# A change to a kernel

A Trainium2 kernel in raw Bass. Each change is traced through the code before it is run; then its result is given, and at the end why.

## The inputs

The reference program's inputs, by name, type and shape:

~~~text
x: float32 [1, 128, 256, 256]
L0_conv_nonbatched_bias: float32 [1, 8, 256, 256]
L0_conv_Wq: float32 [256, 256]
L0_conv_Wk: float32 [256, 256]
L0_conv_Wv: float32 [256, 256]
L0_conv_Wg: float32 [256, 256]
L0_conv_gating_bias: float32 [256]
L0_conv_Wo: float32 [256, 256]
L0_conv_bo: float32 [256]
L1_conv_mask: float32 [1, 128, 256]
L1_conv_nonbatched_bias: float32 [1, 8, 256, 256]
L1_conv_w_qkv: float32 [768, 256]
L1_conv_w_gate: float32 [256, 256]
L1_conv_gating_bias: float32 [256]
L1_conv_w_o: float32 [256, 256]
L1_conv_b_o: float32 [256]
~~~

## The kernel

This version passes the check below. Parts that the changes do not touch are left out, as marked.

~~~python
import itertools
import concourse.bass as bass
import concourse.mybir as mybir
from contextlib import ExitStack
ROWS, TOK, CH, HEADS, HC = 128, 256, 256, 8, 32
P = 128
CT = CH // P
TT = TOK // P
HG = HEADS // 4
GROUP = 8
W_SCALE = 256.0
GATED_SCALE = 16.0
V_SCALE = GATED_SCALE / 2
SCALING = HC ** -0.5
# ... lines 15 to 17 left out
MAX_K = (96, 98)
EXP_K = 100
GN_EPS = 1e-5
# ... lines 21 to 26 stand in the diff
def place(h):
    return h % 4 * HG + h // 4
class Row:
    def __init__(self, layer, turns, off, unroll=UNROLL):
        self.layer, self.turns, self.off, self.unroll = layer, turns, off, unroll
    def plus(self, n):
        return Row(self.layer, self.turns, self.off + n, self.unroll)
    def active(self):
        return not isinstance(self.turns, int) or 0 <= self.off < ROWS
    def last(self):
# ... lines 37 to 45 left out
    def count(self, per_row, c):
        return self.turns * (self.unroll * per_row) + ((self.off + self.layer * ROWS) * per_row + c)
    def lap(self, n, per_lap, c):
        return self.turns * (self.unroll // n * per_lap) + ((self.off + self.layer * ROWS) // n * per_lap + c)
def slots(engine, layer, body, unroll=UNROLL):
# ... lines 51 to 57 left out
def last_rows(layer):
    return [Row(layer, 0, ROWS - 6 + n) for n in range(6)]
def wait(engine, sem, value, passed=None):
    if isinstance(value, int) and value <= 0:
        return
    engine.wait_ge(sem, value)
    if passed is not None and not isinstance(value, int):
        engine.sem_inc(passed, 1)
def build(nc, a, out):
    f32, f16 = mybir.dt.float32, mybir.dt.float16
    AXIS = mybir.AxisListType
# ... lines 69 to 74 left out
    with ctx:
        def sb(name, shape, dt):
            return ctx.enter_context(nc.sbuf_tensor(name, shape, dt))
        def sem(name):
            return ctx.enter_context(nc.semaphore(name))
        bias_q = sb("bias_q", [P, HEADS, TT, TOK], f32)
        bias_k = sb("bias_k", [P, HEADS, TT, TOK], f32)
        w_hi = [[sb(f"w_hi{l}{m}", [P, CT, CH], f16) for m in "qkvg"] for l in range(2)]
# ... lines 83 to 85 left out
        out_bias = sb("out_bias", [P, 2, CT], f32)
        gate_bias = sb("gate_bias", [P, 2, CT], f32)
# ... lines 88 to 100 stand in the diff
        layer_sum = sb("layer_sum", [P, CT], f32)
# ... lines 102 to 107 stand in the diff
        rstd = sb("rstd", [P, CT], f32)
        shift_x = sb("shift_x", [P, CT], f32)
        x_in = sb("x_in", [P, 2, CT, TOK], f32)
# ... lines 111 to 117 left out
        v_sb = sb("v_sb", [P, 4, TT, CH], f32)
        gate_tanh = sb("gate_tanh", [P, 4, HG, TOK], f32)
        row_max = sb("row_max", [P, 2, HEADS * TT], f32)
        coarse = sb("coarse", [HEADS * TT, 2, P], f16)
        fine = sb("fine", [HEADS * TT, 2, P], f16)
# ... lines 123 to 129 stand in the diff
        gated_hi = sb("gated_hi", [P, 2, HG, TOK], f16)
        gated_lo = sb("gated_lo", [P, 2, HG, TOK], f16)
        attn = sb("attn", [P, 2, CT, TOK], f32)
# ... lines 133 to 136 left out
        x_stat = [t.rearrange("p h t k -> p (h t k)").rearrange("p (i c t) -> p i c t", i=2, c=CT)[:, i]
# ... lines 138 to 140 left out
        max_bank = [bank(f"max_bank{i}") for i in range(2)]
        exp_bank = [bank(f"exp_bank{i}") for i in range(2)]
        pa, pb = bank("proj_a"), bank("proj_b")
        av_bank, den_bank = bank("av_bank"), bank("den_bank")
        shift_ps = pb[0:HEADS * TT, 0, 0:P]
        sp_passed, pool_passed, act_passed, dve_passed = (sem(f"{e}_passed") for e in ("sp", "pool", "act", "dve"))
        const_in, w_in, mask_in = sem("const_in"), sem("w_in"), sem("mask_in")
        bias_q_in, bias_k_in = sem("bias_q_in"), sem("bias_k_in")
# ... lines 149 to 154 stand in the diff
        mask_step = sem("mask_step")
        norm_v, norm_c, norm_avg, norm_std = sem("norm_v"), sem("norm_c"), sem("norm_avg"), sem("norm_std")
        x_loaded = [sem(f"x_loaded{i}") for i in range(2)]
        x_norm_ready, x_hi_ready, x_lo_ready = sem("x_norm_ready"), sem("x_hi_ready"), sem("x_lo_ready")
        q_psum, k_psum, g_psum, v_psum = sem("q_psum"), sem("k_psum"), sem("g_psum"), sem("v_psum")
        qk_psum = [q_psum, k_psum]
        qk_hi_ready = [sem("q_hi_ready"), sem("k_hi_ready")]
        qk_f32_ready = [sem("q_f32_ready"), sem("k_f32_ready")]
        qk_lo_ready = [sem("q_lo_ready"), sem("k_lo_ready")]
        stack_in = [sem(f"stack_in{i}") for i in range(4)]
        STACK_INC = [6 * 16, 8 * 16]
        v_ready, gate_ready = sem("v_ready"), sem("gate_ready")
        max_psum, max_done = sem("max_psum"), sem("max_done")
        coarse_ready, fine_ready = sem("coarse_ready"), sem("fine_ready")
        shift_psum = sem("shift_psum")
        shift_in = [sem(f"shift_in{i}") for i in range(4)]
        SHIFT_INC = [2 * 16, 3 * 16]
        exp_psum, logits_ready = sem("exp_psum"), sem("logits_ready")
        probs_ready, sum_ready = sem("probs_ready"), sem("sum_ready")
        av_psum, den_psum = sem("av_psum"), sem("den_psum")
        avg_ready, den_left = sem("avg_ready"), sem("den_left")
        recip_part_ready, recip_ready = sem("recip_part_ready"), sem("recip_ready")
        gated_ready, out_psum = sem("gated_ready"), sem("out_psum")
        gated_hi_ready, gated_lo_ready = sem("gated_hi_ready"), sem("gated_lo_ready")
        res_in = [sem(f"res_in{i}") for i in range(4)]
        out_left = sem("out_left")
        y_ready, stats_ready, centre_ready = sem("y_ready"), sem("stats_ready"), sem("centre_ready")
        y_out = [sem(f"y_out{i}") for i in range(4)]
# ... lines 183 to 191 left out
        def channel_major(x, first, n):
            return x.rearrange("(c p) t -> p c t", p=P)[:, :, bass.ds(first, n)]
# ... lines 194 to 202 stand in the diff
                sp.dma_start(x_stat[i], channel_major(a["xT"], i * STAT_TOK, STAT_TOK)).then_inc(stat_in[i], 16)
            for l in range(2):
# ... lines 205 to 211 left out
            sp.dma_start(ident[:, :], a["ident"]).then_inc(const_in, 16)
            for i, n in enumerate(("L0_conv_gating_bias", "L1_conv_gating_bias")):
# ... lines 214 to 228 stand in the diff
            sp.wait_ge(mask_out, 16)
            sp.wait_ge(stack_init, 64)
            def load_bias_q(l):
                if l:
                    sp.wait_ge(max_done, 8 * ROWS)
                sp.dma_start(bias_q[:, :, :, :], a["bias_q"][l]).then_inc(bias_q_in, 16)
            def load_bias_k(l):
# ... lines 236 to 242 stand in the diff
                wait(sp, coarse_ready, r.count(1, 1), sp_passed)
                if r.layer == 1:
                    sp.dma_start(stack[0][MASK_ROW:MASK_ROW + 2, i], a["k_rows"][0:2]).then_inc(shift_in[i], 16)
                sp.dma_start(stack[0][MASK_ROW + 2:MASK_ROW + 3, i], coarse[:, b]).then_inc(shift_in[i], 16)
                wait(sp, fine_ready, r.count(1, 1), sp_passed)
                sp.dma_start(stack[0][MASK_ROW + 3:MASK_ROW + 4, i], fine[:, b]).then_inc(shift_in[i], 16)
            def slot(s):
                l = s.layer
                if s.active():
                    i = s.ring(4)
                    wait(sp, exp_psum, s.plus(-4).count(8, 8), sp_passed)
# ... lines 254 to 260 left out
                if s.active():
                    i, b = s.ring(4), s.ring(2)
                    for m, part, ready, where in ((0, qk_hi, qk_hi_ready, (0, 1)), (1, qk_hi, qk_hi_ready, (0, 2)),
                                                  (0, qk_lo, qk_lo_ready, (2,)), (1, qk_lo, qk_lo_ready, (1,))):
                        wait(sp, ready[m], s.count(1, 1), sp_passed)
                        for w in where:
                            sp.dma_start(stack[m][HC * w:HC * (w + 1), i], part[m][:, b]).then_inc(stack_in[i], 16)
# ... lines 268 to 271 left out
            def drain(l):
                _, _, _, _, r126, r127 = last_rows(l)
                send_shift(r126)
                if l == 0:
                    sp.wait_ge(x_norm_ready, ROWS)
                    for i in range(2):
                        sp.wait_ge(y_out[i], 16 * (ROWS // 4 - 2))
                        sp.dma_start(x_in[:, i], channel_major(x1, i * TOK, TOK)).then_inc(x_loaded[i], 16)
                send_shift(r127)
                if l == 0:
                    sp.wait_ge(logits_ready, 8 * (ROWS - 1) + 1)
# ... lines 283 to 287 left out
            for i in range(4):
                sp.wait_ge(y_out[i], 16 * (ROWS // 2))
        @block.gpsimd
        def _(pool):
            scaled = itertools.count(1)
            def low_weights(stage, hi, lo):
# ... lines 294 to 304 stand in the diff
                    low_weights(w_stage[:, l, m], w_hi[l][m], w_lo[l][m])
            for l in range(2):
# ... lines 307 to 309 left out
            pool.tensor_scalar(half_gate_bias[:, :, :], gate_bias[:, :, :], 0.5, 1.0, ALU.mult, ALU.mult
                               ).then_inc(gate_bias_ready, 1)
            def slot(s):
# ... lines 313 to 324 left out
                if r.active():
# ... lines 326 to 329 left out
                    wait(pool, x_hi_ready, r.count(1, 1), pool_passed)
                    pool.tensor_tensor(x_lo[:, i], x_norm[:, i], x_hi[:, i], ALU.subtract).then_inc(x_lo_ready, 1)
                if s.plus(-5).active():
                    residual(s.plus(-5))
            def normalise(r):
                wait(pool, avg_ready, r.count(1, 1))
                wait(pool, recip_ready, r.count(1, 1), pool_passed)
                pool.tensor_tensor(gated[:, r.ring(2)].rearrange("p g t -> p (g t)"),
                                   avg[:, :, :].rearrange("p g t -> p (g t)"),
                                   recip[:, :], ALU.mult).then_inc(gated_ready, 1)
            def low_gated(r):
                b = r.ring(2)
                wait(pool, out_psum, r.plus(-2).count(1, 1))
                wait(pool, gated_hi_ready, r.count(1, 1), pool_passed)
                pool.tensor_tensor(gated_lo[:, b], gated[:, b], gated_hi[:, b], ALU.subtract
                                   ).then_inc(gated_lo_ready, 1)
            def residual(r):
                i = r.ring(4)
                wait(pool, res_in[i], r.lap(4, 16, 16))
                wait(pool, out_left, r.count(1, 1), pool_passed)
                pool.tensor_tensor(y[:, i], y[:, i], attn[:, r.ring(2)], ALU.add).then_inc(y_ready, 1)
            def drain(l):
                _, r123, r124, r125, r126, _ = last_rows(l)
# ... lines 353 to 364 stand in the diff
                normalise(r126)
                low_gated(r126)
                residual(r125)
                residual(r126)
                pool.sem_inc(sum_ready, 2)
            def low_half(r, m):
                b = r.ring(2)
                wait(pool, qk_f32_ready[m], r.count(1, 1), pool_passed)
                wait(pool, qk_hi_ready[m], r.count(1, 1), pool_passed)
                q = r.plus(-2)
                wait(pool, stack_in[q.ring(4)], stack_full(q), pool_passed)
                pool.tensor_tensor(qk_lo[m][:, b], qk_f32[m][:, b], qk_hi[m][:, b], ALU.subtract
# ... lines 377 to 383 stand in the diff
                slots(pool, l, slot)
# ... lines 385 to 390 stand in the diff
                    act.activation(w_hi[l][m][:, :, :], w_stage[:, l, m], ACT.Copy, scale=W_SCALE
                                   ).then_inc(w_hi_ready, 1)
# ... lines 393 to 395 left out
            def exponentials(r, g, tiles):
                l, i = r.layer, r.ring(2)
                if 0 in tiles:
                    wait(act, logits_ready, r.count(8, 4 * g + 4), act_passed)
                for t in tiles:
                    pr = probs[:, i, 4 * g:4 * (g + 1), t, :]
                    if l:
                        act.activation(pr, pr, ACT.Exp, bias=mask_bias[:, bass.ds(r.index(), 1), t]
                                       ).then_inc(probs_ready, 1)
                    else:
                        act.activation(pr, pr, ACT.Exp).then_inc(probs_ready, 1)
# ... lines 407 to 420 left out
            def high_gated(r):
                if r.active():
# ... lines 423 to 425 left out
                    act.activation(gated_hi[:, b], gated[:, b], ACT.Copy).then_inc(gated_hi_ready, 1)
# ... lines 427 to 431 left out
            def load_residual(r):
                i = r.ring(4)
                wait(act, y_out[i], r.plus(-4).lap(4, 16, 16), act_passed)
                if r.layer == 0:
                    wait(act, stats_ready, r.plus(-4).count(1, 1), act_passed)
                act.dma_start(y[:, i], channel_major(src[r.layer], r.index() * TOK, TOK)).then_inc(res_in[i], 16)
            def store(r):
                i = r.ring(4)
                wait(act, y_ready, r.count(1, 1), act_passed)
                act.dma_start(channel_major(dst[r.layer], r.index() * TOK, TOK), y[:, i]).then_inc(y_out[i], 16)
            def squares(r):
                if r.layer == 0:
                    if r.off == 0 and isinstance(r.turns, int):
                        act.wait_ge(centre_ready, 2)
                    wait(act, y_ready, r.count(1, 1))
                    for c in range(CT):
                        op = act.activation(attn[:, r.ring(2), c], y[:, r.ring(4), c], ACT.Square, bias=neg_centre[:, c:c + 1],
                                            accum_out=row_square[:, c, bass.ds(r.index(), 1)])
                    op.then_inc(stats_ready, 1)
            def add_out_bias(r):
                l, i = r.layer, r.ring(2)
                act.wait_ge(out_psum, r.count(1, 1))
                wait(act, y_ready, r.plus(-2).count(1, 1))
                if l == 0:
                    wait(act, stats_ready, r.plus(-2).count(1, 1))
                else:
                    act.wait_ge(stats_ready, ROWS)
                for c in range(CT):
                    kept = {"accum_out": row_sum[:, c, bass.ds(r.index(), 1)]} if l == 0 else {}
                    op = act.activation(attn[:, i, c], pa[:, c, :], ACT.Identity, bias=out_bias[:, l, c:c + 1],
                                        scale=1.0 / (W_SCALE * GATED_SCALE), **kept)
                op.then_inc(out_left, 1)
            def slot(s):
# ... lines 465 to 476 left out
                if r.active() and s.active():
                    i = r.ring(2)
                    wait(act, x_norm_ready, r.plus(-2).count(1, 1), act_passed)
                    act.dma_start(x_in[:, i], channel_major(src[l], r.index() * TOK, TOK)).then_inc(x_loaded[i], 16)
# ... lines 481 to 483 left out
                if r.active():
                    i = r.ring(2)
                    if r.off == 0 and isinstance(r.turns, int):
                        act.wait_ge(norm_v, 6 * (l + 1))
                        act.wait_ge(w_lo_ready, 10)
                    wait(act, x_lo_ready, r.plus(-2).count(1, 1))
                    act.wait_ge(x_loaded[i], r.lap(2, 16, 16))
                    for c in range(CT):
                        op = act.activation(x_norm[:, i, c], x_in[:, i, c], ACT.Identity,
                                            bias=shift_x[:, c:c + 1], scale=rstd[:, c:c + 1])
                    op.then_inc(x_norm_ready, 1)
                if s.active():
                    act.wait_ge(v_psum, s.count(1, 1))
                    wait(act, av_psum, s.plus(-4).count(2, 2))
                    act.activation(v_sb[:, s.ring(4)], pa[:, :, :], ACT.Copy, scale=V_SCALE / W_SCALE).then_inc(v_ready, 1)
# ... lines 499 to 511 left out
                if r.active():
                    i = r.ring(2)
                    act.wait_ge(x_norm_ready, r.count(1, 1))
# ... lines 515 to 520 stand in the diff
                    act.wait_ge(g_psum, s.count(1, 1))
                    wait(act, avg_ready, s.plus(-4).count(1, 1))
                    for g in range(HG):
                        op = act.activation(gate_tanh[:, s.ring(4), g], pb[:, g, :], ACT.Tanh,
                                            bias=half_gate_bias[:, l, g:g + 1], scale=0.5 / W_SCALE)
# ... lines 526 to 528 left out
                if l == 1 and isinstance(s.turns, int) and s.off == 1:
                    for i in range(4):
                        act.wait_ge(y_out[i], 16 * (ROWS // 4))
                    act.wait_ge(stats_ready, ROWS)
            def drain(l):
                r122, r123, r124, r125, r126, r127 = last_rows(l)
                coarse_shift(r126)
                exponentials(r125, 0, [0, 1])
                load_residual(r123)
                high_gated(r123)
                store(r122)
# ... lines 540 to 557 stand in the diff
                squares(r124)
                high_gated(r126)
                add_out_bias(r125)
                high_gated(r127)
                store(r125)
                add_out_bias(r126)
                squares(r125)
                add_out_bias(r127)
                store(r126)
# ... lines 567 to 578 stand in the diff
                slots(act, l, slot)
                drain(l)
# ... lines 581 to 596 stand in the diff
            op.then_inc(mask_step, 1)
            dve.wait_ge(mask_step, 1)
            dve.tensor_scalar(mask_pc[:, 0, :], mask_row[:, :], 1.0 / COARSE, None, ALU.mult).then_inc(mask_step, 1)
            dve.wait_ge(mask_step, 2)
            dve.scalar_tensor_tensor(out=mask_row[:, :], in0=mask_pc[:, 0, :], scalar=-COARSE, in1=mask_row[:, :],
# ... lines 602 to 631 stand in the diff
                    dve.wait_ge(centre_ready, 1)
                    dve.tensor_scalar(neg_centre[:, :], centre[:, :], -1.0, None, ALU.mult).then_inc(centre_ready, 1)
                dve.wait_ge(norm_avg, 2 * l + 1)
                dve.tensor_tensor(centred[:, :], pa[:, 0, 0:CT], mean_var[:, :, 0], ALU.subtract).then_inc(norm_v, 1)
                dve.tensor_scalar(neg_mean[:, :], pa[:, 0, 0:CT], -1.0, None, ALU.mult)
# ... lines 637 to 643 stand in the diff
                dve.reciprocal(rstd[:, :], std[:, :]).then_inc(norm_v, 1)
                dve.wait_ge(norm_v, 6 * l + 5)
                dve.tensor_tensor(shift_x[:, :], neg_mean[:, :], rstd[:, :], ALU.mult).then_inc(norm_v, 1)
            def maxima(r, h):
                i = r.ring(2)
                if h == 0 and isinstance(r.turns, int) and r.off == 0:
                    dve.wait_ge(bias_q_in, 16 * (r.layer + 1))
                wait(dve, max_psum, r.count(8, h + 1), dve_passed)
                for t in range(TT):
                    op = dve.tensor_tensor_reduce(out=max_bank[h % 2][:, t, :], in0=max_bank[h % 2][:, t, :],
                                                  in1=bias_q[:, h, t, :], scale=1.0 / FINE, scalar=-3.0e38,
                                                  op0=ALU.add, op1=ALU.max, accum_out=row_max[:, i, TT * place(h) + t:TT * place(h) + t + 1])
                op.then_inc(max_done, 1)
            def logits(r, h):
                if h == 0 and isinstance(r.turns, int) and r.off == 0:
# ... lines 659 to 665 stand in the diff
                i = r.ring(2)
                dve.wait_ge(coarse_ready, r.count(1, 1))
                dve.scalar_tensor_tensor(out=fine[:, i], in0=coarse[:, i], scalar=COARSE / FINE, in1=shift_ps,
                                         op0=ALU.mult, op1=ALU.add).then_inc(fine_ready, 1)
            def gated_average(r, av):
                dve.wait_ge(av_psum, r.count(2, 2))
                wait(dve, gated_ready, r.plus(-1).count(1, 1))
                dve.scalar_tensor_tensor(out=avg[:, :, :], in0=gate_tanh[:, r.ring_slice(4)].rearrange(
# ... lines 674 to 684 stand in the diff
                wait(dve, gated_ready, r.plus(-1).count(1, 1))
                dve.transpose(recip[:, :].rearrange("p (b o) -> p b o", o=HC),
                              recip_part[:, :].unsqueeze(2).broadcast_to([P, HG * TOK // HC, HC])
                              ).then_inc(recip_ready, 1)
            def last_gated(r):
# ... lines 690 to 692 left out
                dve.tensor_tensor(gated[:, b].rearrange("p g t -> p (g t)"), avg[:, :, :].rearrange("p g t -> p (g t)"),
                                  recip[:, :], ALU.mult).then_inc(gated_ready, 1)
# ... lines 695 to 697 left out
                dve.tensor_tensor(gated_lo[:, b], gated[:, b], gated_hi[:, b], ALU.subtract).then_inc(gated_lo_ready, 1)
            def last_residual(r):
# ... lines 700 to 702 left out
                dve.wait_ge(out_left, r.count(1, 1))
                dve.tensor_tensor(y[:, i], y[:, i], attn[:, r.ring(2)], ALU.add).then_inc(y_ready, 1)
# ... lines 705 to 723 left out
            def drain(l):
                _, _, r124, r125, r126, r127 = last_rows(l)
# ... lines 726 to 757 left out
                last_gated(r127)
                last_residual(r127)
            for l in range(2):
                normalisation(l)
                slots(dve, l, slot, 2)
                drain(l)
# ... lines 764 to 776 stand in the diff
                        lhs, rhs = w[l][m][:, c, cut], x[:, b, c, :]
                    op = pe.matmul(ps[:, tile, :], lhs, rhs, start=(n == 0), stop=(n == len(terms) - 1))
                if last is not None:
                    op.then_inc(last, 1)
            def logits(r, h, of_max):
                i = r.ring(4)
                q, k = stack[0][:, i, place(h)], stack[1][:, i, place(h)]
                if of_max:
                    wait(pe, max_done, r.count(8, h - 1))
                    n, bank_, done = MAX_K[r.layer], max_bank[h % 2], max_psum
                    for t in range(TT):
                        op = pe.matmul(bank_[:, t, :], q[0:n, t * P:(t + 1) * P], k[0:n, :], start=True, stop=True)
                else:
                    wait(pe, logits_ready, r.count(8, h - 1))
                    n, bank_, done = EXP_K, exp_bank[h % 2], exp_psum
                    for t in range(TT):
                        op = pe.matmul(bank_[:, t, :], k[0:n, t * P:(t + 1) * P], q[0:n, :], start=True, stop=True)
                op.then_inc(done, 1)
            def average_group(r, g, bank_):
                pe.wait_ge(probs_ready, r.count(4, 2 * g + 2))
                for t in range(TT):
                    for j in range(4):
                        h = 4 * g + j
                        op = pe.matmul(bank_[HC * j:HC * (j + 1), g, :], v_sb[:, r.ring(4), t, HC * h:HC * (h + 1)],
                                       probs[:, r.ring(2), h, t, :], start=(t == 0), stop=(t == TT - 1))
                op.then_inc(av_psum, 1)
# ... lines 803 to 811 stand in the diff
                for g in range(HG):
                    average_group(r, g, av_bank)
                wait(pe, den_left, r.plus(-1).count(1, 1))
                for g in range(HG):
                    pe.wait_ge(sum_ready, r.count(2, g + 1))
                    denominators(r, g, den_bank, [probs_sum[:, g]])
# ... lines 818 to 839 left out
            def slot(s):
                for step in range(8):
# ... lines 842 to 848 left out
                    r = s.plus(-3 if step < 8 - EXP_LAG else -2)
                    if r.active():
                        if h == 0:
                            pe.wait_ge(shift_in[r.ring(4)], shift_full(r))
                        logits(r, h, False)
                    if step == 1 and s.active():
# ... lines 855 to 861 stand in the diff
                        wait(pe, gate_ready, s.plus(-1).count(1, 1))
# ... lines 863 to 865 left out
                    if step == 3 and s.active():
# ... lines 867 to 875 left out
                    if step == 6 and r.active():
                        pe.wait_ge(v_ready, s.count(1, 1))
# ... lines 878 to 881 left out
                    if step == 7 and r.active():
                        average(r)
# ... lines 884 to 889 stand in the diff
                    pe.wait_ge(v_ready, (l + 1) * ROWS)
                    wait(pe, out_left, r.plus(-1).count(1, 1))
                    pe.wait_ge(gated_lo_ready, r.count(1, 1))
# ... lines 893 to 918 stand in the diff
                drain_output(r126)
                drain_output(r127)
            for l in range(2):
                pe.wait_ge(norm_v, 6 * l + 1)
# ... lines 923 to 928 stand in the diff
    import numpy as np
# ... lines 930 to 933 left out
    x = np.ascontiguousarray(get("x")[0].transpose(2, 0, 1).reshape(CH, ROWS * TOK))
# ... lines 935 to 939 left out
    bias = np.stack([get("L0_conv_nonbatched_bias")[0], get("L1_conv_nonbatched_bias")[0]])
# ... lines 941 to 968 left out
~~~

## The check

Each version is built for the chip and then run in the instruction-level simulator with its race detector on. The run must end, and the outputs must be finite and agree with the reference within bounds. A version can fail by a data race, a semaphore race, a deadlock, NaN or inf, wrong values, a read of memory that it has not written, or a refusal by the build. The simulator fills memory that was never written with NaN and refuses most reads of bytes that still belong to an earlier tile.

## Change 1, to the kernel above

~~~diff
--- before.py
+++ after.py
@@ -21,6 +21,7 @@
 STAT_TOK = 1024
 STAT_LOADS = ROWS * TOK // STAT_TOK
 STAT_BUFS = 4
+STAT_TURNS = STAT_LOADS // STAT_BUFS
 EXP_LAG = 4
 UNROLL = 4
 FIRST_LOOP, LAST_LOOP = 8, 124
@@ -88,13 +89,22 @@
         half_gate_bias = sb("half_gate_bias", [P, 2, CT], f32)
         group_avg = sb("group_avg", [P, P], f32)
         ident = sb("ident", [P, P], f32)
-        ones = sb("ones", [P, HC], f32)
+        head_ones = sb("head_ones", [P, HG, HC], f32)
         mask_bias = sb("mask_bias", [P, ROWS, TT], f32)
         mask_row = sb("mask_row", [P, TOK], f32)
         mask_pc = sb("mask_pc", [P, 2, TOK], f16)
-        stats = sb("stats", [P, CT, ROWS * TOK // 512, 6], f32)
+        stats = sb("stats", [P, CT, STAT_TURNS * (STAT_BUFS - 1) * (STAT_TOK // 512), 6], f32)
         row_sum = sb("row_sum", [P, CT, ROWS], f32)
         row_square = sb("row_square", [P, CT, ROWS], f32)
+        part_sum = sb("part_sum", [P, CT, STAT_TURNS], f32)
+        part_square = sb("part_square", [P, CT, STAT_TURNS], f32)
+        start_mv = sb("start_mv", [P, CT, 2], f32)
+        neg_start = sb("neg_start", [P, CT], f32)
+        act_mv = sb("act_mv", [P, CT, 2], f32)
+        early_mv = sb("early_mv", [P, CT, 2], f32)
+        late_mv = sb("late_mv", [P, CT, 2], f32)
+        both_mv = sb("both_mv", [P, CT, 2], f32)
+        delta = sb("delta", [P, CT, 2], f32)
         mean_x = sb("mean_x", [P, CT], f32)
         centre = sb("centre", [P, CT], f32)
         neg_centre = sb("neg_centre", [P, CT], f32)
@@ -102,6 +112,7 @@
         layer_square = sb("layer_square", [P, CT], f32)
         mean_var = sb("mean_var", [P, CT, 2], f32)
         centred = sb("centred", [P, CT], f32)
+        offset = sb("offset", [P, CT], f32)
         spread = sb("spread", [P, CT], f32)
         neg_mean = sb("neg_mean", [P, CT], f32)
         std = sb("std", [P, CT], f32)
@@ -123,7 +134,7 @@
         probs = sb("probs", [P, 2, HEADS, TT, TOK], f32)
         probs_sum = sb("probs_sum", [P, HG, 4, TOK], f32)
         avg = sb("avg", [P, HG, TOK], f32)
-        den_turned = sb("den_turned", [P, HG * TOK], f32)
+        den_turned = sb("den_turned", [P, TOK], f32)
         recip_part = sb("recip_part", [P, HG * TOK // HC], f32)
         recip = sb("recip", [P, HG * TOK], f32)
         gated = sb("gated", [P, 2, HG, TOK], f32)
@@ -149,6 +160,7 @@
         w_out_in = sem("w_out_in")
         stack_init, mask_out = sem("stack_init"), sem("mask_out")
         stat_in = [sem(f"stat_in{i}") for i in range(STAT_BUFS)]
+        act_stat, start_ready, mix, stat_tail = sem("act_stat"), sem("start_ready"), sem("mix"), sem("stat_tail")
         stat_used, w_hi_ready, w_lo_ready = sem("stat_used"), sem("w_hi_ready"), sem("w_lo_ready")
         w_scaled = sem("w_scaled")
         zeroed, mask_fine_ready, gate_bias_ready = sem("zeroed"), sem("mask_fine_ready"), sem("gate_bias_ready")
@@ -194,9 +206,14 @@
         block = ctx.enter_context(nc.Block())
         @block.sync
         def _(sp):
+            def stat_free(c, i):
+                if i == 0:
+                    wait(sp, act_stat, 4 * c, sp_passed)
+                else:
+                    wait(sp, stat_used, 3 * c + (i - 3), sp_passed)
             def load_stat(c):
                 for i in range(STAT_BUFS):
-                    wait(sp, stat_used, STAT_BUFS * c + (i + 1 - STAT_BUFS), sp_passed)
+                    stat_free(c, i)
                     sp.dma_start(x_stat[i], channel_major(a["xT"], c * (STAT_BUFS * STAT_TOK) + i * STAT_TOK, STAT_TOK)
                                  ).then_inc(stat_in[i], 16)
             for i in range(STAT_BUFS):
@@ -214,15 +231,20 @@
                 sp.dma_start(gate_bias[:, i, :], a[n]).then_inc(const_in, 16)
             for i, n in enumerate(("L0_conv_bo", "L1_conv_b_o")):
                 sp.dma_start(out_bias[:, i, :], a[n]).then_inc(const_in, 16)
-            with sp.Fori(1, 3) as c:
+            with sp.Fori(1, STAT_TURNS - 1) as c:
                 load_stat(c)
-            sp.wait_ge(zeroed, 3)
+            c = STAT_TURNS - 1
+            for i in range(STAT_BUFS):
+                stat_free(c, i)
+                first, part = (c * STAT_BUFS + i) * STAT_TOK, STAT_TOK // (2 if i == STAT_BUFS - 1 else 1)
+                for n in range(0, STAT_TOK, part):
+                    sp.dma_start(x_stat[i][:, :, n:n + part], channel_major(a["xT"], first + n, part)
+                                 ).then_inc(stat_tail if n else stat_in[i], 16)
+            for i in range(2):
+                sp.dma_start(x_in[:, i], channel_major(a["xT"], i * TOK, TOK)).then_inc(x_loaded[i], 16)
+            sp.wait_ge(zeroed, 5)
             for i in range(4):
                 sp.dma_start(stack[1][MASK_ROW:MASK_ROW + 4, i], a["k_rows"]).then_inc(stack_init, 16)
-            for i in range(2):
-                sp.dma_start(x_in[:, i], channel_major(a["xT"], i * TOK, TOK)).then_inc(x_loaded[i], 16)
-            with sp.Fori(3, STAT_LOADS // STAT_BUFS) as c:
-                load_stat(c)
             sp.wait_ge(mask_step, 3)
             sp.dma_start(mask_dram.rearrange("b r t -> b (r t)"), mask_pc[:, :, :].rearrange("p r t -> p (r t)")
                          ).then_inc(mask_out, 16)
@@ -236,7 +258,8 @@
                 if l:
                     sp.wait_ge(logits_ready, 8 * ROWS)
                 else:
-                    sp.wait_ge(stat_used, STAT_LOADS)
+                    sp.wait_ge(stat_used, STAT_LOADS // STAT_BUFS * (STAT_BUFS - 1))
+                    sp.wait_ge(act_stat, 4 * STAT_TURNS)
                 sp.dma_start(bias_k[:, :, :, :], a["bias_k"][l]).then_inc(bias_k_in, 16)
             def send_shift(r):
                 i, b = r.ring(4), r.ring(2)
@@ -294,11 +317,15 @@
                 pool.tensor_scalar(stage, stage, W_SCALE, 1.0, ALU.mult, ALU.mult).then_inc(w_scaled, 1)
                 pool.wait_ge(w_scaled, next(scaled))
                 pool.tensor_tensor(lo[:, :, :], stage, hi[:, :, :], ALU.subtract).then_inc(w_lo_ready, 1)
-            pool.memset(ones[:, :], 1.0).then_inc(zeroed, 1)
+            pool.memset(head_ones[:, :, :], 0.0).then_inc(zeroed, 1)
+            pool.wait_ge(zeroed, 1)
+            for g in range(HG):
+                pool.memset(head_ones[:, g, g:g + 1], 1.0).then_inc(zeroed, 1)
+                pool.wait_ge(zeroed, g + 2)
             for m in range(2):
-                pool.wait_ge(zeroed, m + 1)
+                pool.wait_ge(zeroed, m + 3)
                 pool.memset(stack[m][MASK_ROW:P, :, :, :], 0.0).then_inc(zeroed, 1)
-            pool.wait_ge(zeroed, 3)
+            pool.wait_ge(zeroed, 5)
             for l in range(2):
                 for m in range(4):
                     pool.wait_ge(w_hi_ready, 4 * l + m + 1)
@@ -353,12 +380,12 @@
                 normalise(r123)
                 key_sum(r125, 0)
                 low_gated(r123)
+                key_sum(r125, 1)
                 residual(r123)
-                key_sum(r125, 1)
+                normalise(r124)
+                low_gated(r124)
                 key_sum(r126, 0)
-                normalise(r124)
                 key_sum(r126, 1)
-                low_gated(r124)
                 residual(r124)
                 normalise(r125)
                 low_gated(r125)
@@ -377,7 +404,7 @@
                                    ).then_inc(qk_lo_ready[m], 1)
             def key_sum(r, g):
                 wait(pool, probs_ready, r.count(4, 2 * g + 2), pool_passed)
-                wait(pool, den_psum, r.plus(-1).count(2, g + 1), pool_passed)
+                wait(pool, den_psum, r.plus(-1).count(1, 1), pool_passed)
                 pr = probs[:, r.ring(2), 4 * g:4 * (g + 1)]
                 pool.tensor_tensor(probs_sum[:, g], pr[:, :, 0, :], pr[:, :, 1, :], ALU.add).then_inc(sum_ready, 1)
             for l in range(2):
@@ -385,6 +412,18 @@
                 drain(l)
         @block.scalar
         def _(act):
+            scratch = [t.rearrange("p i c t -> p (i c t)") for t in (attn, y, gated, v_sb)]
+            def part_statistics(c, first):
+                act.wait_ge(stat_in[0], c * 16 + 16)
+                for k in range(4):
+                    ct, out_ = k % 2, scratch[k][:, 0:STAT_TOK]
+                    if not first:
+                        act.wait_ge(act_stat, c * 4 + (k - 3))
+                    acc = (part_sum if k < 2 else part_square)[:, ct, bass.ds(c, 1)]
+                    act.activation(out_, x_stat[0][:, ct], ACT.Identity if k < 2 else ACT.Square,
+                                   bias=neg_start[:, ct:ct + 1], accum_out=acc).then_inc(act_stat, 1)
+            act.wait_ge(start_ready, 2)
+            part_statistics(0, True)
             act.wait_ge(w_in, 16 * 8)
             for l in range(2):
                 for m in range(4):
@@ -515,6 +554,8 @@
                     wait(act, g_psum, r.plus(-2).count(1, 1))
                     wait(act, v_psum, r.plus(-2).count(1, 1))
                     act.activation(x_hi[:, i], x_norm[:, i], ACT.Copy).then_inc(x_hi_ready, 1)
+                    if r.off == 0 and isinstance(r.turns, int):
+                        act.preload_act_table_set("exp_and_others")
                 if s.active():
                     if s.off == 0 and isinstance(s.turns, int) and l == 0:
                         act.wait_ge(gate_bias_ready, 1)
@@ -540,18 +581,18 @@
                 squares(r122)
                 load_residual(r124)
                 coarse_shift(r127)
-                add_out_bias(r123)
                 load_residual(r125)
                 exponentials(r125, 1, [0, 1])
+                add_out_bias(r123)
+                exponentials(r126, 0, [0, 1])
                 store(r123)
                 squares(r123)
-                exponentials(r126, 0, [0, 1])
                 load_residual(r126)
                 exponentials(r126, 1, [0, 1])
                 high_gated(r124)
                 load_residual(r127)
+                add_out_bias(r124)
                 exponentials(r127, 0, [0, 1])
-                add_out_bias(r124)
                 exponentials(r127, 1, [0, 1])
                 store(r124)
                 high_gated(r125)
@@ -567,12 +608,13 @@
                 squares(r126)
                 store(r127)
                 squares(r127)
+            with act.Fori(1, STAT_TURNS) as c:
+                part_statistics(c, False)
             for l in range(2):
                 act.preload_act_table_set("sqrt_and_others")
                 act.wait_ge(norm_avg, 2 * l + 2)
                 act.wait_ge(norm_v, 6 * l + 4)
                 act.activation(std[:, :], spread[:, :], ACT.Sqrt).then_inc(norm_std, 1)
-                act.preload_act_table_set("exp_and_others")
                 if l:
                     for i in range(4):
                         act.wait_ge(y_out[i], 16 * (ROWS // 4 - 1))
@@ -581,16 +623,43 @@
         @block.vector
         def _(dve):
             n = STAT_TOK // 512
-            def statistics(c):
-                for i in range(STAT_BUFS):
-                    dve.wait_ge(stat_in[i], c * 16 + 16)
-                    for ct in range(CT):
-                        for t in range(n):
-                            op = dve.bn_stats(stats[:, ct, bass.ds(c * (STAT_BUFS * n) + (i * n + t), 1), :],
-                                              x_stat[i][:, ct, t * 512:(t + 1) * 512])
-                    op.then_inc(stat_used, 1)
-            with dve.Fori(0, 3) as c:
-                statistics(c)
+            def statistics(c, i):
+                dve.wait_ge(stat_in[i], c * 16 + 16)
+                for ct in range(CT):
+                    for t in range(n):
+                        op = dve.bn_stats(stats[:, ct, bass.ds(c * (3 * n) + ((i - 1) * n + t), 1), :],
+                                          x_stat[i][:, ct, t * 512:(t + 1) * 512])
+                op.then_inc(stat_used, 1)
+            def aggregate(mv, first, last):
+                for ct in range(CT):
+                    op = dve.bn_aggr(mv[:, ct, :], stats[:, ct, first:last, :].rearrange("p a b -> p (a b)"))
+                return op
+            mixed = itertools.count(1)
+            def step_of(op):
+                op.then_inc(mix, 1)
+                dve.wait_ge(mix, next(mixed))
+            def combine(out_, a_, n_a, b_, n_b):
+                n_ = n_a + n_b
+                step_of(dve.tensor_tensor(delta[:, :, 0], b_[:, :, 0], a_[:, :, 0], ALU.subtract))
+                step_of(dve.scalar_tensor_tensor(out=out_[:, :, 0], in0=delta[:, :, 0], scalar=n_b / n_, in1=a_[:, :, 0],
+                                                 op0=ALU.mult, op1=ALU.add))
+                dve.tensor_scalar(delta[:, :, 1], a_[:, :, 1], n_a / n_, None, ALU.mult).then_inc(mix, 1)
+                next(mixed)
+                step_of(dve.tensor_tensor(delta[:, :, 0], delta[:, :, 0], delta[:, :, 0], ALU.mult))
+                step_of(dve.scalar_tensor_tensor(out=delta[:, :, 1], in0=b_[:, :, 1], scalar=n_b / n_, in1=delta[:, :, 1],
+                                                 op0=ALU.mult, op1=ALU.add))
+                return dve.scalar_tensor_tensor(out=out_[:, :, 1], in0=delta[:, :, 0], scalar=n_a * n_b / n_ ** 2,
+                                                in1=delta[:, :, 1], op0=ALU.mult, op1=ALU.add)
+            statistics(0, 1)
+            dve.wait_ge(stat_used, 1)
+            aggregate(start_mv, 0, n).then_inc(start_ready, 1)
+            dve.wait_ge(start_ready, 1)
+            dve.tensor_scalar(neg_start[:, :], start_mv[:, :, 0], -1.0, None, ALU.mult).then_inc(start_ready, 1)
+            statistics(0, 2)
+            statistics(0, 3)
+            with dve.Fori(1, 3) as c:
+                for i in range(1, STAT_BUFS):
+                    statistics(c, i)
             dve.wait_ge(mask_in, 32)
             for t in (mask_bias[:, :, :], mask_row[:, :]):
                 op = dve.tensor_scalar(t, t, -1.0, 1e9, ALU.add, ALU.mult)
@@ -602,30 +671,48 @@
                                      op0=ALU.mult, op1=ALU.add).then_inc(mask_fine_ready, 1)
             dve.wait_ge(mask_fine_ready, 1)
             dve.tensor_scalar(mask_pc[:, 1, :], mask_row[:, :], 1.0 / FINE, None, ALU.mult).then_inc(mask_step, 1)
-            with dve.Fori(3, STAT_LOADS // STAT_BUFS) as c:
-                statistics(c)
+            with dve.Fori(3, STAT_TURNS - 1) as c:
+                for i in range(1, STAT_BUFS):
+                    statistics(c, i)
+            c = STAT_TURNS - 1
+            statistics(c, 1)
+            dve.wait_ge(stat_used, 3 * c)
+            aggregate(early_mv, 0, 3 * n * c).then_inc(mix, 1)
+            next(mixed)
+            statistics(c, 2)
+            tokens = STAT_TURNS * STAT_TOK
+            dve.wait_ge(act_stat, 4 * STAT_TURNS)
+            dve.tensor_reduce(act_mv[:, :, 0], part_sum[:, :, :], AXIS.X, ALU.add)
+            step_of(dve.tensor_reduce(act_mv[:, :, 1], part_square[:, :, :], AXIS.X, ALU.add))
+            step_of(dve.tensor_scalar(act_mv[:, :, 0], act_mv[:, :, 0], 1.0 / tokens, None, ALU.mult))
+            step_of(dve.tensor_tensor(delta[:, :, 0], act_mv[:, :, 0], act_mv[:, :, 0], ALU.mult))
+            dve.scalar_tensor_tensor(out=act_mv[:, :, 1], in0=act_mv[:, :, 1], scalar=1.0 / tokens, in1=delta[:, :, 0],
+                                     op0=ALU.mult, op1=ALU.subtract)
+            step_of(dve.tensor_tensor(act_mv[:, :, 0], act_mv[:, :, 0], neg_start[:, :], ALU.subtract))
+            step_of(combine(both_mv, early_mv, 3 * c, act_mv, STAT_TURNS))
+            dve.wait_ge(stat_in[3], c * 16 + 16)
+            for t in range(n):
+                if t:
+                    dve.wait_ge(stat_tail, 16)
+                for ct in range(CT):
+                    op = dve.bn_stats(stats[:, ct, c * (3 * n) + (2 * n + t), :], x_stat[3][:, ct, t * 512:(t + 1) * 512])
+            op.then_inc(stat_used, 1)
             def normalisation(l):
                 if l:
-                    n = ROWS * TOK
-                    dve.wait_ge(stats_ready, ROWS)
-                    dve.tensor_reduce(layer_sum[:, :], row_sum[:, :, :], AXIS.X, ALU.add)
-                    dve.tensor_reduce(layer_square[:, :], row_square[:, :, :], AXIS.X, ALU.add).then_inc(centre_ready, 1)
+                    dve.wait_ge(out_left, ROWS)
+                    dve.tensor_reduce(layer_sum[:, :], row_sum[:, :, :], AXIS.X, ALU.add).then_inc(centre_ready, 1)
                     dve.wait_ge(centre_ready, 3)
-                    dve.tensor_scalar(layer_sum[:, :], layer_sum[:, :], 1.0 / n, None, ALU.mult).then_inc(centre_ready, 1)
+                    dve.tensor_scalar(layer_sum[:, :], layer_sum[:, :], 1.0 / (ROWS * TOK), None, ALU.mult).then_inc(centre_ready, 1)
                     dve.wait_ge(centre_ready, 4)
-                    dve.tensor_tensor(mean_var[:, :, 0], layer_sum[:, :], mean_x[:, :], ALU.add)
-                    dve.tensor_tensor(centred[:, :], layer_sum[:, :], out_bias[:, 0, :], ALU.subtract
+                    dve.tensor_tensor(mean_var[:, :, 0], layer_sum[:, :], mean_x[:, :], ALU.add).then_inc(norm_v, 1)
+                    dve.tensor_tensor(offset[:, :], layer_sum[:, :], out_bias[:, 0, :], ALU.subtract
                                       ).then_inc(centre_ready, 1)
                     dve.wait_ge(centre_ready, 5)
-                    dve.tensor_tensor(centred[:, :], centred[:, :], centred[:, :], ALU.mult).then_inc(centre_ready, 1)
-                    dve.wait_ge(centre_ready, 6)
-                    dve.scalar_tensor_tensor(out=mean_var[:, :, 1], in0=layer_square[:, :], scalar=1.0 / n,
-                                             in1=centred[:, :], op0=ALU.mult, op1=ALU.subtract).then_inc(norm_v, 1)
+                    dve.tensor_tensor(offset[:, :], offset[:, :], offset[:, :], ALU.mult).then_inc(centre_ready, 1)
                 else:
-                    dve.wait_ge(stat_used, STAT_LOADS)
-                    for c in range(CT):
-                        op = dve.bn_aggr(mean_var[:, c, :], stats[:, c, :, :].rearrange("p a b -> p (a b)"))
-                    op.then_inc(norm_v, 1)
+                    dve.wait_ge(stat_used, 3 * STAT_TURNS)
+                    step_of(aggregate(late_mv, 3 * n * (STAT_TURNS - 1), 3 * n * STAT_TURNS))
+                    combine(mean_var, both_mv, 3 * (STAT_TURNS - 1) + STAT_TURNS, late_mv, 3).then_inc(norm_v, 1)
                     dve.wait_ge(norm_v, 1)
                     dve.tensor_copy(mean_x[:, :], mean_var[:, :, 0])
                     dve.tensor_tensor(centre[:, :], mean_var[:, :, 0], out_bias[:, 0, :], ALU.add).then_inc(centre_ready, 1)
@@ -637,7 +724,16 @@
                 dve.wait_ge(norm_v, 6 * l + 2)
                 dve.tensor_tensor(centred[:, :], centred[:, :], centred[:, :], ALU.mult).then_inc(norm_v, 1)
                 dve.wait_ge(norm_v, 6 * l + 3)
-                dve.tensor_tensor(mean_var[:, :, 1], mean_var[:, :, 1], centred[:, :], ALU.add).then_inc(norm_c, 1)
+                if l:
+                    dve.wait_ge(centre_ready, 6)
+                    dve.tensor_tensor(centred[:, :], centred[:, :], offset[:, :], ALU.subtract).then_inc(centre_ready, 1)
+                    dve.wait_ge(stats_ready, ROWS)
+                    dve.tensor_reduce(layer_square[:, :], row_square[:, :, :], AXIS.X, ALU.add).then_inc(centre_ready, 1)
+                    dve.wait_ge(centre_ready, 8)
+                    dve.scalar_tensor_tensor(out=mean_var[:, :, 1], in0=layer_square[:, :], scalar=1.0 / (ROWS * TOK),
+                                             in1=centred[:, :], op0=ALU.mult, op1=ALU.add).then_inc(norm_c, 1)
+                else:
+                    dve.tensor_tensor(mean_var[:, :, 1], mean_var[:, :, 1], centred[:, :], ALU.add).then_inc(norm_c, 1)
                 dve.wait_ge(norm_avg, 2 * l + 2)
                 dve.tensor_scalar(spread[:, :], pb[:, 0, 0:CT], GN_EPS, None, ALU.add).then_inc(norm_v, 1)
                 dve.wait_ge(norm_std, l + 1)
@@ -659,7 +755,7 @@
                     dve.wait_ge(bias_k_in, 16 * (r.layer + 1))
                 dve.wait_ge(exp_psum, r.count(8, h + 1))
                 if h % 4 == 0:
-                    wait(dve, den_psum, r.plus(-2).count(2, h // 4 + 1))
+                    wait(dve, den_psum, r.plus(-2).count(1, 1))
                 dve.tensor_tensor(probs[:, r.ring(2), h], exp_bank[h % 2][:, :, :], bias_k[:, h], ALU.add
                                   ).then_inc(logits_ready, 1)
             def fine_shift(r):
@@ -674,11 +770,12 @@
                     "p o g t -> p (o g) t"), scalar=1.0,
                                          in1=av[:, :, :], op0=ALU.add, op1=ALU.mult).then_inc(avg_ready, 1)
             def turn_denominator(r, den):
-                dve.wait_ge(den_psum, r.count(2, 2))
-                dve.transpose(den_turned[:, :], den[:, :, :].rearrange("p g t -> p (g t)")).then_inc(den_left, 1)
+                dve.wait_ge(den_psum, r.count(1, 1))
+                dve.transpose(den_turned[:, :], den[:, 0, :]).then_inc(den_left, 1)
             def invert(r):
                 dve.wait_ge(den_left, r.count(1, 1))
-                dve.reciprocal(recip_part[:, :], den_turned[:, :].rearrange("p (b o) -> p b o", o=HC)[:, :, 0]
+                dve.reciprocal(recip_part[:, :].rearrange("p (g b) -> p g b", g=HG),
+                               den_turned[:, :].rearrange("p (b o) -> p o b", o=HC)[:, 0:HG, :]
                                ).then_inc(recip_part_ready, 1)
             def turn_reciprocal(r):
                 dve.wait_ge(recip_part_ready, r.count(1, 1))
@@ -764,13 +861,18 @@
         @block.tensor
         def _(pe):
             pe.wait_ge(const_in, 96)
-            pe.wait_ge(zeroed, 3)
+            pe.wait_ge(zeroed, 5)
             pe.wait_ge(w_lo_ready, 10)
+            def keep_busy(n, bank_):
+                for _ in range(n):
+                    pe.matmul(bank_[:, 0, :], w_hi[0][0][:, 0, 0:P], w_hi[0][0][:, 0, :], start=True, stop=True)
             def project(r, m, ps, tile, last):
                 l, b = r.layer, r.ring(2)
                 terms = [(w, x, c) for w, x in ((w_hi, x_hi), (w_lo, x_hi), (w_hi, x_lo)) for c in range(CT)]
                 cut = slice(tile * P, (tile + 1) * P)
                 for n, (w, x, c) in enumerate(terms):
+                    if m == 0 and tile == 0 and n == 4:
+                        pe.wait_ge(x_lo_ready, r.count(1, 1))
                     if m == 2:
                         lhs, rhs = x[:, b, c, cut], w[l][m][:, c, :]
                     else:
@@ -803,9 +905,10 @@
             def denominators(r, g, bank_, parts):
                 for t, part in enumerate(parts):
                     for j in range(4):
-                        op = pe.matmul(bank_[HC * j:HC * (j + 1), g, :], ones[:, :], part[:, j, :],
-                                       start=(t == 0), stop=(t == len(parts) - 1))
-                op.then_inc(den_psum, 1)
+                        op = pe.matmul(bank_[HC * j:HC * (j + 1), 0, :], head_ones[:, g], part[:, j, :],
+                                       start=(g == 0 and t == 0), stop=(g == HG - 1 and t == len(parts) - 1))
+                if g == HG - 1:
+                    op.then_inc(den_psum, 1)
             def average(r):
                 wait(pe, avg_ready, r.plus(-1).count(1, 1))
                 pe.wait_ge(v_ready, r.count(1, 1))
@@ -855,7 +958,6 @@
                         wait(pe, v_ready, s.plus(-1).count(1, 1))
                         wait(pe, out_left, s.plus(-6).count(1, 1))
                         pe.wait_ge(x_hi_ready, s.count(1, 1))
-                        pe.wait_ge(x_lo_ready, s.count(1, 1))
                         project(s, 0, pa, 0, None)
                         project(s, 0, pa, 1, q_psum)
                     if step == 2 and s.active():
@@ -884,6 +986,8 @@
                     r = s.plus(-1)
                     if step == 7 and r.active():
                         maxima_rows(r)
+                    if step == 7 and isinstance(s.turns, int) and s.off == 0:
+                        keep_busy(20, den_bank)
             def drain(l):
                 _, r123, r124, r125, r126, r127 = last_rows(l)
                 def drain_output(r):
@@ -893,26 +997,32 @@
                     output(r, 0)
                     output(r, 1)
                 pe.wait_ge(stack_in[r127.ring(4)], stack_full(r127))
+                pe.wait_ge(v_ready, (l + 1) * ROWS)
                 for h in range(2):
                     logits(r127, h, True)
                 for h in (4, 5):
                     logits(r125, h, False)
                 for h in range(2, 8):
                     logits(r127, h, True)
+                    keep_busy(4, pa)
                 maxima_rows(r127)
-                drain_output(r123)
                 for h in (6, 7):
                     logits(r125, h, False)
                 pe.wait_ge(shift_in[r126.ring(4)], shift_full(r126))
-                for h in range(8):
+                for h in range(2):
                     logits(r126, h, False)
+                drain_output(r123)
+                for h in range(2, 8):
+                    logits(r126, h, False)
+                    keep_busy(2, max_bank[1])
                 average(r125)
                 pe.wait_ge(shift_in[r127.ring(4)], shift_full(r127))
-                for h in range(6):
+                for h in range(2):
                     logits(r127, h, False)
                 drain_output(r124)
-                for h in (6, 7):
+                for h in range(2, 8):
                     logits(r127, h, False)
+                    keep_busy(2, max_bank[1])
                 average(r126)
                 average_last(r127)
                 drain_output(r125)
@@ -923,6 +1033,7 @@
                 pe.matmul(pa[:, 0, 0:CT], group_avg[:, :], mean_var[:, :, 0], start=True, stop=True).then_inc(norm_avg, 1)
                 pe.wait_ge(norm_c, l + 1)
                 pe.matmul(pb[:, 0, 0:CT], group_avg[:, :], mean_var[:, :, 1], start=True, stop=True).then_inc(norm_avg, 1)
+                keep_busy(20, den_bank)
                 slots(pe, l, slot)
                 drain(l)
 def kernel(**inputs):
~~~

### Trace

1. Hunks in order.
- `STAT_TURNS` = 8 (32 loads / 4 buffers).
- Buffers: `ones` becomes `head_ones` [P,2,32], `stats` shrinks to 48 records per channel tile, `den_turned` halves; small moment tiles and `offset` are added.
- Semaphores `act_stat`, `start_ready`, `mix`, `stat_tail`.
- SP: `stat_free`, a split last turn, moved `x_in` loads, `zeroed` 5, a new `load_bias_k` wait.
- Pool: `head_ones` fill, drain order, `den_psum` counted once per row.
- ACT: `part_statistics`, moved table preloads, drain order.
- DVE: moments split and combined, layer-1 variance reordered, denominators in `den[:, 0, :]`.
- PE: `keep_busy` into `den_bank`, `pa`, `max_bank[1]`; later `x_lo_ready` wait; accumulated denominators; drain order.

2. Statistics buffers. DVE consumes i = 1..3 and increments `stat_used`, ending turn c at 3c+3. Reloading buffer i for turn c waits `3 * c + (i - 3)`: for c=1, i=1 that is 1, the release of turn 0's buffer 1; for c=4, i=2 it is 11 = 3·3+2. ACT makes four increments per turn, and buffer 0 waits `4 * c`. SP's loop covers turns 1 to 6, then turn 7 explicitly. DVE covers 0, 1–2, 3–6, 7; ACT covers 0, then 1–7.

Does the split load satisfy `stat_in[3]`? Its eighth increment comes from the first half, giving 128 = 7·16+16; the second half posts 16 on `stat_tail`, awaited at `t` = 1. Both halves are covered.

3. Record indices: `c * (3 * n) + ((i - 1) * n + t)` with n=2 gives 0..1 at turn 0 buffer 1, 22..23 at turn 3 buffer 3, and 46..47 at the end, inside 48. The early aggregate takes 0..41 after `stat_used` 21; the late one takes 42..47 after 24. `start_mv` takes 0..1 after `stat_used` 1.

4. Arithmetic. ACT sums x−start and its square over 8192 tokens; subtracting `neg_start` restores the mean after `delta` holds the squared shifted mean. The weights are 21 early, 8 ACT, then 29 against 3, total 32. In `combine`, the mean uses n_b/n and the variance adds δ²·n_a·n_b/n², the usual pooled formula. `delta[:, :, 0]` is squared only after the mean step's `mix` wait. The bare `then_inc(mix, 1)` is paired with `next(mixed)`, so the counter stays exact. Operations without their own increment precede a later DVE operation that is awaited, and the Trainium skill's VectorE page holds that queue strict FIFO. No stale read results.

5. Scratch: can ACT's writes into `attn`, `y`, `gated`, `v_sb` meet later users? Each reuse waits `act_stat` at 4(c−1)+k+1, its own earlier write. The first `x_norm` waits `norm_v` 6, which DVE reaches only after `act_stat` 32; later row work, including the `y` loads, depends on that chain. Each scratch view holds at least 1024 elements where its shape is printed (`attn`: 2·2·256).

Does the bias load overwrite statistics? `load_bias_k` waits 24 and 32, the final values. The order of the two bias calls is in left-out lines.

6. Fill: `zeroed` runs 1, 2, 3 for `head_ones`, then m waits 3 and 4, finishing at 5. SP and PE wait 5. No stack preset precedes its memset.

7. Denominator. `head_ones[:, g]` has ones in column g only, so partition 32j+g of `den[:, 0, :]` receives head (g,j); other rows receive zero. `start` is set for g=0 in each of four disjoint quadrants; g=1 adds. After 32×32 transposes, token 32b+o of head g sits at partition 32j+o, column 32b+g. The view `p o b` with `0:HG` therefore produces [g,b], matching `recip_part` index 8g+b. The zero rows never reach `reciprocal`. One increment after g=1 agrees with every visible `count(1, 1)`. `den_left` of the preceding row still guards the bank.

Could the stronger wait deadlock? `logits(r, 0)` needs row r−2's denominator, made at step 7 a slot before row r starts at step 4. It closes.

8. Layer-1 moments. `centre_ready` goes 3, 4, 5, 6 for sum, scale, offset and square, then 7 and 8. `norm_v` stays six per layer: `mean_var` mean gives 7, `centred` 8, its square 9, then 10, 11, 12. The variance is square/n + centred² − offset², as before. `row_sum` is protected by `out_left` 128 and `row_square` by `stats_ready` 128. The earlier PE write to `pa` follows `out_left` 128, so its ACT reader has finished.

9. `project`: the six terms place `x_lo` at n=4 and 5; the wait stands at n==4 of the first projection, so all uses follow it. The preload moves behind `x_hi`. The intervening visible ACT functions are Identity and Copy; the ScalarE page names copy and identity as filler in every set. Tanh and Exp follow.

10. Drain order, followed as a cycle search. PE sends logits of r125 6,7, then r126 0,1, then output r123. ACT takes exponentials r125 group 1 before `add_out_bias(r123)`, so Pool's `key_sum(r125, 1)` can finish and `residual(r123)` follows `out_left`. `normalise(r124)` and `low_gated(r124)` need `high_gated(r124)`, which follows exponentials of r126; those need logits of r126, which do not need `key_sum(r126, …)`. PE's `average(r125)` then releases `key_sum(r126, 0)`. Output r124 sits between r127's logits 1 and 2, and ACT's `add_out_bias(r124)` now precedes r127 exponentials. The visible chain advances.

11. `keep_busy`. It reads `w_hi[0][0]`, complete by `w_lo_ready` 10. Uses of `den_bank` precede the layer's first averages; at layer 1 PE has waited `norm_c` 2, issued after DVE's previous drain. `max_bank[1]` is used after `maxima_rows(r127)`, which consumes r127's maxima, though its wait is in left-out lines.

The hard one is `keep_busy(4, pa)`. `v_ready` clears the V reader. Has ACT's `add_out_bias(r122)` left `pa`? The explicit `out_left` wait in `drain_output(r123)` now comes later. PE first waits `stack_in` of r127, `logits_ready` of r125 and `max_done` of r127. Pool's `residual(r122)` waits `out_left` and precedes `normalise(r123)`; DVE's `gated_average(r124)` waits the resulting `gated_ready`. ACT's `coarse_shift(r126)` also feeds DVE. Whether DVE crosses either before `maxima(r127, 0)` lies in left-out drain lines. The order is possible but not shown; a fault is not shown either.

12. Space and operands: `stats` loses 768 bytes per partition and `den_turned` 1024, more than the printed additions. PSUM operands stay on PE, ACT and DVE; Pool's new operands are SBUF.

13. No certain failure follows. The riskiest access is the `pa` filler: `wait_ge(v_ready, (l + 1) * ROWS)` closes its V reader, and r122's output depends on unseen order. A data race there ranks first among residual risks, then a stale count in left-out drain code. The forecast is a pass with moderate confidence.

Verdict before the run: it passes the check (chance of passing: 69 in 100).

### Result

The version failed with a data race.

~~~text
PsumBankConflict: PSUM bank conflict (core 0): PE WRITE(proj_a) and the earlier Activation READ(proj_a) both use PSUM bank 4, partitions 0-31, and nothing orders them: the earlier instruction is Activation instruction #2933 and engine PE is only synchronized with Activation instructions through #2931.
Prior Instruction I-2894 : ACT Activation out=[dt.float32@attn_set+256:[[1024, 128], [1, 256]], dt.float32@row_sum_set+250:[[256, 128], [1, 1]]] in=[dt.float32@proj_a_set+256:[[512, 128], [1, 256]], dt.float32@out_bias_set+1:[[4, 128], [1, 1]], 0.000244140625, 0] func=ActivationFunctionType.Identity  update:S[out_left]++1
Current Instruction I-8528 :  PE Matmult out=[dt.float32@proj_a_set:[[512, 128], [1, 256]]] in=[dt.float16@w_hi0q_set:[[512, 128], [1, 256]], dt.float16@w_hi0q_set:[[512, 128], [1, 128]]] start_tensor_calc=True stop_tensor_calc=True tile_size=(128, 128) tile_position=(0, 0) 
~~~

## Trying a fix

Steps 11 and 13 name this risk: `keep_busy(4, pa)` without row 122's `out_left`. The ACT read is `add_out_bias(r122)`, c=1: `row_sum` offset 250 = 128+122. PE is synchronized through ACT #2931; the read is #2933. Before the filler PE must wait for `r123.plus(-1).count(1, 1)`.

~~~diff
--- before.py
+++ after.py
@@ -1003,4 +1003,5 @@
                 for h in (4, 5):
                     logits(r125, h, False)
+                pe.wait_ge(out_left, r123.plus(-1).count(1, 1))
                 for h in range(2, 8):
                     logits(r127, h, True)
~~~

`out_left` is incremented by the c=1 activation, so the wait at 123 or 251 closes both halves of the read before any filler. Row 123's increment needs its output, which PE issues later, so the count cannot run ahead. A cycle would need ACT to require r127's later maxima before r122's bias; its printed drain starts beyond that row, so this is unlikely. The `max_bank[1]` fillers, which rest on left-out waits, are the main remaining risk. Chance of passing: 82 in 100.

The patched version passed the check.

The run confirms that the `out_left` wait cures the fault; the program was not run on a chip. The wait adds only the missing order before the `pa` fillers and keeps them all, giving up their possible overlap with row 122's output read. It also holds back `maxima_rows(r127)` and the maxima of r127 from h = 2. The forecast's "printed drain starts beyond that row" is inexact: `store(r122)` and `squares(r122)` stand there. Its argument against a cycle guessed at left-out lines.

## Why change 1 failed

The rule is per bank and partitions, not per byte: the filler writes one half of the bank while ACT reads the other, so they still need an order. The PSUM page of the Trainium skill says that an overlapping TensorE write and ScalarE read of one bank and quadrant raises `PSUM_COLLISION` and can return wrong data, so the fault could show on a chip as well. That was not run.

Before the change no printed filler wrote `pa` there, and `drain_output(r123)` carried its own `out_left` wait ahead of its writes.

The trace in hindsight. Step 11 reached the right place and stopped short. It noted that the `out_left` wait "now comes later", then ended with "a fault is not shown either", and step 13 forecast a pass. It leaned on a possible chain through Pool's `residual(r122)`, `normalise(r123)` and DVE's `gated_average(r124)`, without showing that PE waited on anything it produced.

The printed lines gave the warning, and the message settles that the left-out lines do not order the two accesses. `wait(pe, out_left, s.plus(-6).count(1, 1))` at row 127 covers row 121, and the first printed PE wait on `out_left` that covers row 122 is in `drain_output(r123)`, after the filler. The patched version puts that count ahead of it and passes.

Step 4 also credits the VectorE page with the strict-FIFO rule. It stands on the PSUM and TensorE pages, and the VectorE page warns that its DRAIN does not make a same-engine read-after-write safe. Step 10 is also wrong that `normalise(r124)` needs `high_gated(r124)`: its printed waits are `avg_ready` and `recip_ready`, and of the two calls it is `low_gated` that waits `gated_hi_ready`.

To carry over. When filler matmuls are added to a PSUM bank, or a waiting block is moved past them, find, for every earlier access by another engine to the same bank and partitions, the wait or chain of waits that now puts it before the filler. A wait for one access does not by itself cover a later one.
